# Sharing the construction of the source one-hot rows between the Vector and Scalar engines in the adjacency-building loop

A Trainium2 kernel in raw Bass, reviewed for correctness before it was run.

## The reference

~~~python
import numpy as np
import jax
import jax.numpy as jnp
def _softmax(x, axis=-1):
    return jax.nn.softmax(x, axis=axis)
def _gelu(x):
    return jax.nn.gelu(x, approximate=True)
def _silu(x):
    return jax.nn.silu(x)
def _sigmoid(x):
    return jax.nn.sigmoid(x)
def _layernorm(x, axis=-1, eps=1e-05):
    m = jnp.mean(x, axis=axis, keepdims=True)
    v = jnp.var(x, axis=axis, keepdims=True)
    return (x - m) / jnp.sqrt(v + eps)
def _scatter_add(tgt, idx, src, axis=0):
    return tgt.at[idx].add(src)
def _segment_sum(src, seg, n):
    return jax.ops.segment_sum(src, seg, n)
kernel_name = 'mk_gnn_resnorm_d2_gnn_r32_2c7373'
def setup_inputs(seed: int=0):
    np.random.seed(seed)
    _w = jnp.asarray
    def _rec_inputs():
        import jax
        import jax.numpy as jnp
        _gk = jax.random.key(seed)
        x = -0.0002117 + 1 * jax.random.normal(jax.random.fold_in(_gk, 1), (3125, 256), jnp.float32)
        src = jax.random.randint(jax.random.fold_in(_gk, 2), (50000,), 0, 3125, jnp.int32)
        dst = jnp.minimum((3125 * jax.random.uniform(jax.random.fold_in(_gk, 3), (50000,)) ** 2.0).astype(jnp.int32), 99999)
        _o = jnp.argsort(dst, stable=True)
        src = src[_o]
        dst = dst[_o]
        edge_attr_3 = -1.09012e-05 + 0.99985 * jax.random.normal(jax.random.fold_in(_gk, 12), (50000, 3), jnp.float32)
        edge_weight = jax.random.uniform(jax.random.fold_in(_gk, 14), (50000,), jnp.float32, 0.0, 1)
        return (x, src, dst, edge_attr_3, edge_weight)
    x, src, dst, edge_attr_3, edge_weight = _rec_inputs()
    def _L0_gnn_setup():
        import jax, jax.numpy as jnp
        import numpy as np
        N_NODES = 3125
        NNZ = 100000
        DIM = 256
        HOPS = 3
        key = jax.random.key(seed)
        ks = jax.random.split(key, 8)
        m = jax.random.normal(ks[0], (N_NODES, DIM), dtype=jnp.float32)
        vals = jax.random.uniform(ks[1], (NNZ,), dtype=jnp.float32)
        scale = 1.0 / np.sqrt(DIM)
        Wn = jax.random.normal(ks[2], (HOPS, DIM, DIM), dtype=jnp.float32) * scale
        bn = jax.random.normal(ks[3], (HOPS, DIM), dtype=jnp.float32) * 0.01
        Ws = jax.random.normal(ks[4], (HOPS, DIM, DIM), dtype=jnp.float32) * scale
        bs = jax.random.normal(ks[5], (HOPS, DIM), dtype=jnp.float32) * 0.01
        rows = jax.random.randint(ks[6], (NNZ,), 0, N_NODES, dtype=jnp.int64)
        cols = jax.random.randint(ks[7], (NNZ,), 0, N_NODES, dtype=jnp.int64)
        return {'m': m, 'vals': vals, 'Wn': Wn, 'bn': bn, 'Ws': Ws, 'bs': bs, 'rows': rows, 'cols': cols}
    _L0_gnn_all = _L0_gnn_setup()
    _L0_gnn_in = {k: v for k, v in _L0_gnn_all.items() if k in ('Wn', 'bn', 'Ws', 'bs')}
    del _L0_gnn_all
    def _L1_gnn_setup():
        import jax, jax.numpy as jnp
        import numpy as np
        N = 50000
        E = 12500
        IN = 256
        H = 8
        D = 32
        EF = 3
        key = jax.random.key(seed)
        ks = jax.random.split(key, 8)
        x = jax.random.normal(ks[0], (N, IN), dtype=jnp.float32)
        edge_index = jax.random.randint(ks[1], (2, E), 0, N, dtype=jnp.int64)
        edge_attr = jax.random.normal(ks[2], (E, EF), dtype=jnp.float32)
        W = jax.random.normal(ks[3], (H * D, IN), dtype=jnp.float32) * np.float32(np.sqrt(2.0 / (IN + H * D)))
        a_src = jax.random.normal(ks[4], (H, D), dtype=jnp.float32) * np.float32(np.sqrt(2.0 / (H + D)))
        a_dst = jax.random.normal(ks[5], (H, D), dtype=jnp.float32) * np.float32(np.sqrt(2.0 / (H + D)))
        edge_W = jax.random.normal(ks[6], (H * D, EF), dtype=jnp.float32) * np.float32(np.sqrt(2.0 / (EF + H * D)))
        edge_b = jnp.zeros((H * D,), dtype=jnp.float32)
        bias = jnp.zeros((H * D,), dtype=jnp.float32)
        return {'x': x, 'W': W, 'a_src': a_src, 'a_dst': a_dst, 'edge_W': edge_W, 'edge_b': edge_b, 'bias': bias, 'edge_attr': edge_attr, 'edge_index': edge_index}
    _L1_gnn_all = _L1_gnn_setup()
    _L1_gnn_in = {k: v for k, v in _L1_gnn_all.items() if k in ('W', 'a_src', 'a_dst', 'edge_W', 'edge_b', 'bias')}
    del _L1_gnn_all
    return {'x': x, 'src': src, 'dst': dst, 'edge_attr_3': edge_attr_3, 'edge_weight': edge_weight, 'L0_gnn_Wn': _L0_gnn_in['Wn'], 'L0_gnn_bn': _L0_gnn_in['bn'], 'L0_gnn_Ws': _L0_gnn_in['Ws'], 'L0_gnn_bs': _L0_gnn_in['bs'], 'L1_gnn_W': _L1_gnn_in['W'], 'L1_gnn_a_src': _L1_gnn_in['a_src'], 'L1_gnn_a_dst': _L1_gnn_in['a_dst'], 'L1_gnn_edge_W': _L1_gnn_in['edge_W'], 'L1_gnn_edge_b': _L1_gnn_in['edge_b'], 'L1_gnn_bias': _L1_gnn_in['bias']}
def reference(x, src, dst, edge_attr_3, edge_weight, L0_gnn_Wn, L0_gnn_bn, L0_gnn_Ws, L0_gnn_bs, L1_gnn_W, L1_gnn_a_src, L1_gnn_a_dst, L1_gnn_edge_W, L1_gnn_edge_b, L1_gnn_bias):
    import jax
    import jax.numpy as jnp
    def _L0_gnn_ref(m, vals, Wn, bn, Ws, bs, rows, cols):
        import jax, jax.numpy as jnp
        import numpy as np
        N_NODES = 3125
        NNZ = 100000
        DIM = 256
        HOPS = 3
        N = m.shape[0]
        hop_num = Wn.shape[0]
        H = m
        for i in range(hop_num):
            msg = H[cols] * vals[:, None]
            Hn = jax.ops.segment_sum(msg, rows, num_segments=N)
            Hn = Hn @ Wn[i].T + bn[i]
            Hs = H @ Ws[i].T + bs[i]
            H = Hn + Hs
            if i != hop_num - 1:
                H = jax.nn.elu(H)
        return H
    def _L1_gnn_ref(x, W, a_src, a_dst, edge_W, edge_b, bias, edge_attr, edge_index):
        import jax, jax.numpy as jnp
        import numpy as np
        N = 50000
        E = 12500
        IN = 256
        H = 8
        D = 32
        EF = 3
        n = x.shape[0]
        h = (x @ W.T).reshape(n, H, D)
        src, dst = (edge_index[0], edge_index[1])
        h_src = h[src]
        h_dst = h[dst]
        alpha = jnp.einsum('ehd,hd->eh', h_src, a_src) + jnp.einsum('ehd,hd->eh', h_dst, a_dst)
        enc = jax.nn.relu(edge_attr @ edge_W.T + edge_b).reshape(-1, H, D)
        alpha = alpha + jnp.sum(enc * h_dst, axis=-1)
        alpha = jnp.where(alpha >= 0, alpha, 0.2 * alpha)
        amax = jax.ops.segment_max(alpha, dst, num_segments=n)
        ex = jnp.exp(alpha - amax[dst])
        denom = jax.ops.segment_sum(ex, dst, num_segments=n)
        attn = ex / jnp.maximum(denom[dst], 1e-10)
        out = jax.ops.segment_sum(h_src * attn[..., None], dst, num_segments=n)
        return out.reshape(n, H * D) + bias
    edge_index = jnp.stack([src, dst])
    x = _layernorm(x + _L0_gnn_ref(x, edge_weight, L0_gnn_Wn, L0_gnn_bn, L0_gnn_Ws, L0_gnn_bs, src, dst), axis=-1)
    x = _layernorm(x + _L1_gnn_ref(x, L1_gnn_W, L1_gnn_a_src, L1_gnn_a_dst, L1_gnn_edge_W, L1_gnn_edge_b, L1_gnn_bias, edge_attr_3, edge_index), axis=-1)
    return x
_drawn_inputs = setup_inputs
def setup_inputs(seed=0):
    import zlib
    import numpy as np
    out = dict(_drawn_inputs(seed))
    spreads = {'L1_gnn_edge_b': (0.0, 0.8), 'L1_gnn_bias': (0.0, 0.1)}
    factors = {'edge_attr_3': 2.862,
     'L0_gnn_bn': 7.26,
     'L0_gnn_bs': 6.295,
     'L1_gnn_a_src': 3.332,
     'L1_gnn_a_dst': 8.0}
    for name, (base, spread) in spreads.items():
        noise = np.random.default_rng([zlib.crc32(name.encode()), seed]).standard_normal(out[name].shape)
        drawn = base * np.exp(spread * noise) if base else spread * noise
        out[name] = jnp.asarray(drawn.astype(out[name].dtype))
    for name, factor in factors.items():
        out[name] = (out[name] * factor).astype(out[name].dtype)
    return out
~~~

## The kernel before

This version passed the check below.

Parts that the change does not touch are left out, as marked.

~~~python
from contextlib import ExitStack
import numpy as np
import concourse.bass as bass
from concourse import mybir
F32 = mybir.dt.float32
BF16 = mybir.dt.bfloat16
I32 = mybir.dt.int32
ALU = mybir.AluOpType
ACT = mybir.ActivationFunctionType
X = mybir.AxisListType.X
P = 128
SHIFT = 7
N = 3125
D = 256
E = 50000
HOPS = 3
HEADS = 8
HD = D // HEADS
EF = 3
U = 8
NW = 26
USED = (N + P - 1) // P
FULLW = N // P
EC = 392
LAST = E - (P - 1) * EC
PADN = USED * P
GROUPS = EC // U
REC = 8
HX = D + HEADS
BIG = 1.0e38
EPS = 1e-5
HI = 32
LO = 16
SW = 256
SG = (N + SW - 1) // SW
NBK = USED * SG
NS = 720
STEPS = NS // U
TRASH = 8
DIG = 64
SEGS = 14
HS = SEGS // 2
SEGC = EC // SEGS
HN = HS * DIG
NC = 416
NCD = NC + 8
NB = NC // 16
LAG = 2
GC = 512
GW = GC // P
NG = (N + GC - 1) // GC
TAIL = N - (NG - 1) * GC
NT = USED * P
NA = 10
MID = 4
assert 0 < LAST < EC and EC % U == 0 and SEGS * SEGC == EC and SEGS % 2 == 0 and SEGC % MID == 0
assert NS % U == 0 and NS >= (P * EC + P * NBK) // P + 1
assert NC % 16 == 0 and NC % U == 0 and NC >= (E + USED * (P - 1)) // P
def build(nc, x, src, dst, edge_attr, edge_weight, Wn, bn, Ws, bs, W, a_src, a_dst, edge_W, edge_b, bias, out):
    with ExitStack() as ctx:
        def sb(name, shape, dt=F32, where=ctx):
            return where.enter_context(nc.sbuf_tensor(name, shape, dt))
        def sem(name):
            return ctx.enter_context(nc.semaphore(name))
        def dram(name, shape):
            return nc.dram_tensor(name, shape, F32, kind="Internal").ap()
        rows_pair = dram("rows_by_pair", [P * NS, REC])
        rows_low = dram("rows_by_low_digit", [P * EC, REC])
        rows_dst = dram("rows_by_dst", [P * NCD, REC])
        adj = dram("adjacency", [NBK + TRASH, P, SW])
        hh_dram = dram("gat_h", [NW * P, D])
        ss_dram = dram("gat_s_src", [NW * P, HEADS])
# ... lines 73 to 78 left out
        ones_b = sb("ones_b", [P, P], BF16)
        ones = sb("ones", [P, P])
        mean_w = sb("mean_w", [P, P])
        iota_f = sb("iota_f", [P, NS])
        iota_b = sb("iota_b", [P, P], BF16)
        lane_f = sb("lane_f", [P, 1])
# ... lines 85 to 90 left out
        place = sb("place", [P, 2, EC], I32)
        block_row = sb("block_row", [1, NS], I32)
        win_late = sb("win_late", [1, NC + U], I32)
        win_next = sb("win_next", [1, NC + U], I32)
        rec = sb("rec", [P, NCD, REC])
        digits = sb("digits", [P, 2 * EC + 3 * MID * SEGS + 6 * DIG + 4 * 2 * HN])
        def carve(at, shape, dt=F32):
            n = int(np.prod(shape)) * (2 if dt == BF16 else 4) // 4
            v = digits[:, at:at + n]
            if dt != F32:
# ... lines 101 to 120 left out
        TERMS = 2 * P + LO + 1
# ... lines 122 to 131 left out
        x_in = sb("x_in", [P, USED, D], F32, sort)
        zeros = sb("zeros", [P, NS * REC], F32, sort)
        iota_i = sb("iota_i", [P, NS], I32, sort)
        lane_i = sb("lane_i", [P, 1], I32, sort)
        tri = sb("tri", [P, P], F32, sort)
# ... lines 137 to 147 left out
        valid = sb("valid", [HI, LO], F32, sort)
        ends_b = sb("ends_b", [HI, LO], F32, sort)
        table0 = sb("table0", [HI, LO], F32, sort)
        table = sb("table", [HI, 2, LO], F32, sort)
        small = sb("small", [HI, 2], F32, sort)
        passed = sb("passed", [HI, NS], F32, sort)
        rank = sb("rank", [P, U], F32, sort)
        pos_i = sb("pos_i", [P, 3, U], I32, sort)
        wraw = sb("wraw", [P, 2, D], F32, sort)
        a_cols = sb("a_cols", [P, 2, 2], F32, sort)
        b_cols = sb("b_cols", [P, 2, HOPS, 2], F32, sort)
        headmask = sb("headmask", [P, P // HD], F32, sort)
        a_blocks = sb("a_blocks", [P, 2, 2 * HEADS], F32, sort)
        ew4 = sb("ew4", [4, D], F32, sort)
        ew_parts = sb("ew_parts", [4, 3, D], BF16, sort)
        sort.close()
        hcur = sb("hcur", [P, USED, D])
        xT = hcur[:, :, :].rearrange("p w d -> p (w d)").rearrange("p (q n) -> p q n", q=2)
        acc = sb("acc", [P, NW, HX])
        work = ExitStack()
        recs_pair = sb("recs_pair", [P, NS, REC], F32, work)
        low_i = sb("low_i", [P, NS], I32, work)
        dlo = sb("dlo", [P, NS], F32, work)
        slo = sb("slo", [P, NS], F32, work)
        bucket = sb("bucket", [P, NS], F32, work)
        same = sb("same", [P, NS + U], F32, work)
        to_row = sb("to_row", [1, 2, NS], F32, work)
        rhot = sb("rhot", [P, 2, U, SW], F32, work)
        lhot = sb("lhot", [P, 2, U, P], F32, work)
        lw = sb("lw", [P, 2, U, P], F32, work)
        merged = sb("merged", [P, U, SW], F32, work)
        work.close()
        ht_t = sb("ht", [P, 2 * NC * HEADS])
        ht = ht_t[:, 0:2 * NT].rearrange("p (q n) -> p q n", q=2)
        x0 = sb("x0", [P, NW, HX])
        s_src = sb("s_src", [P, NW, HEADS])
        hops = ExitStack()
        a_t = sb("a_t", [P, NA, GC], F32, hops)
        zt = sb("zt", [P, 2, GC], F32, hops)
        et = sb("et", [P, 2, GC], F32, hops)
        ex_col = sb("ex_col", [HI, 1], F32, hops)
        started = sb("started", [HI, NC], F32, hops)
        hops.close()
        fst = sb("fst", [P, U, 40], BF16)
        lo_s = sb("lo_s", [P, NC + U])
        lo_si = sb("lo_si", [P, NC], I32)
        alT_t = sb("alT", [P, (NC + 2 * U) * REC])
        stgT = sb("stgT", [P, 2, 2 * D])
        onehot = sb("onehot", [P, 4, P])
        val = sb("val", [P, 4, HX])
        onehotb = sb("onehotb", [P, 4, P], BF16)
        stat = sb("stat", [P, NW, 4])
        ends = sb("ends", [P, NB, 4])
        cin = sb("cin", [P, NB, 2])
        g_even, g_odd = acc[:, 0:USED, 0:D], x0[:, 0:USED, 0:D]
        s_sb = digits[:, 0:NC * HEADS].rearrange("p (c h) -> p c h", h=HEADS)
# ... lines 204 to 223 left out
        bank = [ctx.enter_context(nc.psum_tensor(f"bank{i}", [P, 512], F32)) for i in range(8)]
# ... lines 225 to 254 left out
        s_bks = sem("bucket_step")
        s_lo = sem("los_ready")
        s_dg = sem("digit_step")
        s_doh = sem("digit_onehot_built")
# ... lines 259 to 261 left out
        s_pre = sem("digit_prefix_added")
        s_pick = sem("digit_prefix_read")
        s_rk = sem("digit_rank_taken")
        s_place = sem("digit_places_ready")
        s_ex = sem("window_starts_turned")
        s_exc = sem("window_starts_stored")
        s_win = sem("windows_counted")
        s_low = sem("records_scattered_by_low_digit")
        s_lowb = sem("records_by_low_digit_read_back")
        s_fine = sem("records_scattered_by_dst")
        s_dback = sem("records_by_dst_read_back")
        s_small = sem("small_weights_loaded")
        s_w = sem("weight_block_loaded")
        s_wT_pe = sem("weight_transposed")
        s_wT = sem("weight_stored")
        s_blk = sem("a_blocks_made")
        s_split = sem("parts_split")
        s_xz = sem("x_tail_cleared")
        s_x = sem("x_loaded")
        s_xt = sem("x_transposed")
        s_xT = sem("x_transpose_stored")
        s_l = sem("dst_onehot_made")
        s_lw = sem("dst_onehot_weighted")
        s_r = sem("src_onehot_made")
        s_bmm = sem("step_block_summed")
        s_mrg = sem("step_block_merged")
        s_st = [sem(f"block_stored{i}") for i in range(U)]
        s_a = [sem(f"adjacency_loaded{i}") for i in range(NA)]
        s_amm = sem("adjacency_multiplied")
        s_act = sem("elu_parts")
        s_em = sem("elu_exp_less_1")
        s_free = sem("sums_read")
        s_htz = sem("ht_tail_cleared")
        s_ht = sem("ht_done")
        s_gm = sem("g_multiplied")
        s_G = sem("g_stored")
        s_res = sem("residual_summed")
        s_mean = sem("means_summed")
        s_dev = sem("mean_removed")
        s_sq = sem("deviations_squared")
        s_var = sem("variances_summed")
        s_std = sem("layer_norm_root")
        s_rstd = sem("layer_norm_reciprocal")
        s_x0z = sem("x0_tail_cleared")
        s_lin = sem("window_projected")
        s_kept = sem("h_kept")
        s_xb = sem("x1_turned_back")
        s_x1 = sem("x1_stored")
        s_hst = sem("h_stored")
# ... lines 311 to 357 left out
        def windows(engine, row, c, n):
            return nc.values_load_multi_w_load_instructions(
                row[0:1, bass.ds(c, n)], engines=(engine,), min_val=0, max_val=NW - 1,
                skip_runtime_bounds_check_because="a count of the USED windows, less one")[1]
        def split(eng, parts, full, sem_, q):
# ... lines 363 to 376 left out
        def _(sp):
# ... lines 378 to 399 left out
            sp.dma_start(ew4[EF:EF + 1, :], edge_b.rearrange("(a o) -> a o", a=1)).then_inc(s_small, 16)
            sp.dma_start(bias_b[:, :], bias.rearrange("(a o) -> a o", a=1).broadcast_to([P, D])).then_inc(s_small, 16)
            sp.wait_ge(s_xz, 1)
            sp.dma_start(x_in[0:N - FULLW * P, FULLW, :], x[FULLW * P:N, :]).then_inc(s_x, 16)
# ... lines 404 to 466 left out
        def _(pool):
            pool.memset(identf[:, :], 0.0).then_inc(s_lane, 1)
            pool.memset(ones[:, :], 1.0).then_inc(s_lane, 1)
            pool.iota(iota_i[:, :], [[1, NS]], base=0, channel_multiplier=0).then_inc(s_lane, 1)
            pool.iota(lane_i[:, :], [[1, 1]], base=0, channel_multiplier=1).then_inc(s_lane, 1)
            pool.iota(order_i[:, :], [[1, EC]], base=0, channel_multiplier=EC).then_inc(s_lane, 1)
# ... lines 473 to 541 left out
        RANK_OPS = 2 * SEGC + 2 + 4 * SEGC + 2
# ... lines 543 to 547 left out
        def _(pe):
# ... lines 549 to 563 left out
            pe.matmul(bank[2][0:HI, 0:LO], identf[0:HI, 0:HI], table0[:, :], start=True, stop=False,
                      skip_group_check=True).then_inc(s_seed, 1)
            def spread(t, s, n, cold):
                h, rows = bank[3 + s][0:HI, :], bank[5 + s]
                if not cold:
# ... lines 569 to 635 left out
            def dst_windows():
# ... lines 637 to 639 left out
                pe.wait_ge(s_exc, 2)
                pe.matmul(bank[7][0:1, 0:NC], ones[0:USED, 0:1], started[0:USED, :], start=True, stop=True).then_inc(s_win, 1)
                yield
            for _ in digit_ranks(0):
# ... lines 644 to 665 left out
                        i = pe.transpose(bank[3 + k % 2][:, b * D + a * P:b * D + (a + 1) * P],
                                         x_in[:, w + a, b * P:(b + 1) * P], identf[:, :])
                i.then_inc(s_xt, 1)
            def g_multiply(k, w):
                n = k * USED + w
                if n >= 2:
                    pe.wait_ge(s_G, n - 1)
                h = xT if k == 0 else ht
                for b in range(2):
                    i = pe.matmul(bank[4 + n % 2][:, 0:D], h[:, b, w * P:(w + 1) * P], wT[:, 2 * k, b, :], start=b == 0,
                                  stop=b == 1)
                i.then_inc(s_gm, 1)
            pe.wait_ge(s_xT, len(ahead_x))
            for w in range(USED):
                g_multiply(0, w)
            pe.wait_ge(s_pas, SG)
            for b in range(2):
                pe.matmul(bank[2 * b][:, 0:NS // 2], ones[0:USED, :], passed[0:USED, b * NS // 2:(b + 1) * NS // 2],
                          start=True, stop=True).then_inc(s_bk, 1)
            def step_blocks(t, p, cold):
                pe.wait_ge(s_r, t + 1)
                for j in range(U):
                    s = t * U + j
                    pe.wait_ge(s_lw, s + 1)
                    if not (cold and p == 0 and j < 4):
                        pe.wait_ge(s_mrg, s - 3)
                    pe.matmul(bank[j % 4][:, 0:SW], lw[:, p, j, :], rhot[:, p, j, :], start=True, stop=True).then_inc(s_bmm, 1)
            pe.wait_ge(s_bks, 2)
            step_blocks(0, 0, True)
            step_blocks(1, 1, True)
            with pe.Fori(1, STEPS // 2) as t:
                step_blocks(2 * t, 0, False)
                step_blocks(2 * t + 1, 1, False)
            pe.wait_ge(s_mrg, NS)
            pe.wait_ge(s_G, USED)
            side = dst_windows()
            def means(g):
                pe.wait_ge(s_res, 2 * g + 2)
                for b in range(2):
                    i = pe.matmul(bank[6][:, 0:width(g)], mean_w[:, :], zt[:, b, 0:width(g)], start=b == 0, stop=b == 1)
                i.then_inc(s_mean, 1)
            def variances(g):
                pe.wait_ge(s_sq, 2 * g + 2)
                for b in range(2):
                    i = pe.matmul(bank[7][:, 0:width(g)], mean_w[:, :], et[:, b, 0:width(g)], start=b == 0, stop=b == 1)
                i.then_inc(s_var, 1)
            def project(w):
                pe.wait_ge(s_ht, NG * (HOPS - 1) + w // GW + 1)
                if w >= 2:
# ... lines 715 to 719 left out
            def behind(k, g, w):
# ... lines 721 to 727 left out
                if (g >= 0 and k < HOPS - 1 or g < 0 and k > 0) and w >= 8 and w % 3 == 2:
                    a, b = (k, g) if g >= 0 else (k - 1, NG - 1)
                    if w // 3 - 2 < len(group_windows(b)):
                        pe.wait_ge(s_ht, NG * a + b + 1)
                        g_multiply(a + 1, GW * b + w // 3 - 2)
            def hop(k, g):
# ... lines 734 to 740 left out
                if k:
                    pe.wait_ge(s_ht, NG * (k - 1) + g + 1)
                h = ht if k else xT
                for b in range(2):
                    for a in range(2):
# ... lines 746 to 783 left out
            def score(t, first):
                ws = windows(mybir.EngineType.PE, win_next, t * U, U) if not first else (
                    (None, *windows(mybir.EngineType.PE, win_next, 1, U - 1)))
                for j in range(U):
# ... lines 788 to 800 left out
                    if j % 4 == 1:
                        transpose_features(2 * t + j // 4 + 1, 1 - j // 4)
            def look_up(n, j, w, cold):
                pe.wait_ge(s_ohb, n + 1)
                if not cold:
# ... lines 806 to 821 left out
            for i, (b, n) in enumerate(2 * quads):
                if i >= 2:
                    pe.wait_ge(s_alTs, i - 1)
                a = (s_sb if i < len(quads) else sde).rearrange("p c h -> p (c h)")
                for q in range(n):
                    t = pe.transpose(bank[i % 2][:, q * P:(q + 1) * P], a[:, (b + q) * P:(b + q + 1) * P], identf[:, :])
# ... lines 828 to 835 left out
            def attend(t, first):
                for j in range(U):
# ... lines 838 to 840 left out
                    pe.wait_ge(s_oneh, n + 1)
                    if not (first and j < 4):
                        pe.wait_ge(s_add, n - 3)
                    pe.matmul(bank[4 + j % 4][:, 0:HX], onehot[:, j % 4, :], val[:, j % 4, :], start=True,
# ... lines 845 to 849 left out
        def _(act):
            act.wait_ge(s_seed, 1)
            nc.scalar.copy(table[:, 0, :], bank[2][0:HI, 0:LO]).then_inc(s_tab, 1)
            def stage(c, j):
                nc.scalar.copy(kst[:, j:j + 4], key_f[:, bass.ds(c, 4)]).then_inc(s_kst, 1)
            stage(0, 0)
            stage(4, 4)
# ... lines 857 to 860 left out
            def step(t, last=False):
                for j in range(U):
# ... lines 863 to 866 left out
                    if j % 2:
                        act.wait_ge(s_upd, U // 2 * t + j // 2 + 1)
                        nc.scalar.copy(table[:, (j // 2 + 1) % 2, :], bank[2][0:HI, 0:LO]).then_inc(s_tab, 1)
                    if j % 4 == 1 and not (last and j == 5):
                        store_hiT(2 * t + j // 4 + 1, 1 - j // 4)
            store_hiT(0, 0)
            step(0)
            with act.Fori(1, GROUPS - 1) as t:
                step(t)
            step(GROUPS - 1, True)
            for m in range(2 * HOPS + 1):
                act.wait_ge(s_wT_pe, m + 1)
                o = wT[:, m, :, :] if m < 2 * HOPS else w1T[:, :, 0:D]
                nc.scalar.copy(o, bank[m % 2][:, :].rearrange("p (a o) -> p a o", a=2)).then_inc(s_wT, 1)
            nc.scalar.copy(w1T[:, :, D:], bank[2][:, 0:4 * HEADS].rearrange("p (a o) -> p a o", a=2)).then_inc(s_wT, 1)
            for k, (w, n) in enumerate(ahead_x):
                act.wait_ge(s_xt, k + 1)
                nc.scalar.copy(xT[:, :, w * P:(w + n) * P],
                               bank[3 + k % 2][:, :].rearrange("p (q e) -> p q e", q=2)[:, :, 0:n * P]).then_inc(s_xT, 1)
            def store_g(k, w):
                n = k * USED + w
                act.wait_ge(s_gm, n + 1)
                nc.scalar.copy((g_even, g_odd)[k % 2][:, w, :], bank[4 + n % 2][:, 0:D]).then_inc(s_G, 1)
            for w in range(USED):
                store_g(0, w)
            def weigh(t, p, cold):
                act.wait_ge(s_l, t + 1)
                if not cold:
                    act.wait_ge(s_bmm, U * t - U)
                for j in range(U):
                    nc.scalar.activation(lw[:, p, j, :], lhot[:, p, j, :], ACT.Copy,
                                         scale=recs_pair[:, bass.ds(t * U + j, 1), 2]).then_inc(s_lw, 1)
            weigh(0, 0, True)
            weigh(1, 1, True)
            with act.Fori(1, STEPS // 2) as t:
                weigh(2 * t, 0, False)
                weigh(2 * t + 1, 1, False)
            for k in range(HOPS):
                for g in range(NG):
                    n = k * NG + g
                    wide = width(g)
                    sums = [bank[2 * (n % 2) + b][:, 0:wide] for b in range(2)]
                    if k < HOPS - 1:
                        act.wait_ge(s_amm, USED * (n + 1))
                        if n:
                            act.wait_ge(s_ht, n)
                        for b in range(2):
                            nc.scalar.activation(et[:, b, 0:wide], sums[b], ACT.Exp, bias=bcol[:, k, b:b + 1]).then_inc(s_act, 1)
                        for b in range(2):
                            i = nc.scalar.activation(zt[:, b, 0:wide], sums[b], ACT.Identity, bias=bcol[:, k, b:b + 1])
                        i.then_inc(s_free, 1)
                        for w in group_windows(g):
                            if k == 1 and w == 0:
                                act.wait_ge(s_amm, USED * NG)
                            store_g(k + 1, w)
                    else:
                        for b in range(2):
                            act.wait_ge(s_dev, 2 * g + b + 1)
                            nc.scalar.activation(et[:, b, 0:wide], zt[:, b, 0:wide], ACT.Square).then_inc(s_sq, 1)
                        act.wait_ge(s_var, g + 1)
                        nc.scalar.activation(et[:, 0, 0:wide], bank[7][:, 0:wide], ACT.Sqrt, bias=eps_c[:, 0:1]).then_inc(s_std, 1)
                        for w in group_windows(g):
                            act.wait_ge(s_lin, w + 1)
# ... lines 930 to 941 left out
            def stage_recs(c, j):
                e = rec[:, bass.ds(c, 4), 2:8].bitcast(BF16)
                nc.scalar.copy(fst[:, j:j + 4, 36], lo_s[:, bass.ds(c, 4)]).then_inc(s_fsl, 1)
                for a in range(3):
                    i = nc.scalar.copy(fst[:, j:j + 4, 12 * a:12 * a + 12].rearrange("p c (b f) -> p c b f", b=3),
                                       e[:, :, 4 * a:4 * a + 4].unsqueeze(2).broadcast_to([P, 4, 3, 4]))
                i.then_inc(s_fst, 1)
            stage_recs(0, 0)
            stage_recs(4, 4)
            def keep_s_dst(n, j):
                act.wait_ge(s_hd_, n + 1)
                act.nop(nofuse=True)
                nc.scalar.copy(sde[:, bass.ds(n, 1), :].rearrange("p c h -> p (c h)"),
                               bank[6 + j % 2][:, D:HX]).then_inc(s_sde, 1)
            def store_features(g, s):
                act.wait_ge(s_eaT, g + 1)
                nc.scalar.copy(eaT[:, s, :], bank[s][0:36, 0:2 * P].bitcast(BF16)).then_inc(s_eaTs, 1)
            def score(t):
                for j in range(U):
                    n = t * U + j
                    act.wait_ge(s_enc, n + 1)
                    if not (isinstance(t, int) and j < 4):
                        act.wait_ge(s_prod, n - 3)
                    nc.scalar.activation(encr[:, j % 4, :], bank[4 + j % 2][:, 0:D], ACT.Relu).then_inc(s_relu, 1)
                    if not (isinstance(t, int) and j == 0):
                        keep_s_dst(n - 1, (j - 1) % U)
                    if j % 4 == 2:
# ... lines 969 to 1002 left out
        def _(dve):
# ... lines 1004 to 1009 left out
            dve.wait_ge(s_lane, 8)
            v.tensor_copy(iota_f[:, :], iota_i[:, :]).then_inc(s_const, 1)
            v.tensor_copy(identb[:, :], identf[:, :]).then_inc(s_const, 1)
            v.memset(key_f[:, EC:EC + U], 0.0).then_inc(s_const, 1)
# ... lines 1014 to 1032 left out
            v.tensor_tensor(ohhi[:, :, :], hi_f[:, :].unsqueeze(2).broadcast_to([P, EC, HI]),
                            iota_f[:, 0:HI].unsqueeze(1).broadcast_to([P, EC, HI]), ALU.is_equal).then_inc(s_oh, 1)
            v.tensor_tensor(ohlo[:, :, :], lo_f[:, :].unsqueeze(2).broadcast_to([P, EC, LO]),
                            iota_f[:, 0:LO].unsqueeze(1).broadcast_to([P, EC, LO]), ALU.is_equal).then_inc(s_oh, 1)
            v.scalar_tensor_tensor(out=key_f[:, 0:EC], in0=hi_f[:, :], scalar=float(LO), in1=lo_f[:, :], op0=ALU.mult,
                                   op1=ALU.add).then_inc(s_keys, 1)
# ... lines 1039 to 1069 left out
            def ranks(t, first):
                for q in range(2):
# ... lines 1072 to 1082 left out
                    v.tensor_tensor(terms[:, :, 2 * P:2 * P + LO],
                                    bank[7 * q][:, 0:4 * LO].rearrange("p (c n) -> p c n", c=4),
                                    ohlo[:, bass.ds(t * U + 4 * q, 4), :], ALU.mult).then_inc(s_eq, 1)
                    dve.wait_ge(s_eq, 5 * (2 * t + q + 1))
                    v.tensor_reduce(rank[:, 4 * q:4 * q + 4], terms[:, :, 2 * P:TERMS], X, ALU.add).then_inc(s_rank, 1)
# ... lines 1088 to 1097 left out
            with dve.Fori(1, GROUPS) as t:
                ranks(t, False)
            v.tensor_copy(iota_b[:, :], iota_f[:, 0:P]).then_inc(s_blk, 1)
            v.tensor_copy(lane_f[:, :], lane_i[:, :]).then_inc(s_blk, 1)
            v.tensor_copy(below_b[:, :], triu[:, :]).then_inc(s_dg, 1)
            v.tensor_tensor(rest_b[:, :], ones[:, :], triu[:, :], ALU.subtract).then_inc(s_dg, 1)
            v.memset(ones_b[:, :], 1.0).then_inc(s_dg, 1)
            def digit_onehot(n0, n, i, b):
                if n0 + n >= 4:
                    dve.wait_ge(s_drd, n0 + n - 3)
                v.tensor_tensor(oh[:, n % 4, :, :],
                                digit.rearrange("p (b s i) -> p b s i", b=2, s=HS)[:, b, :, i].unsqueeze(2)
                                .broadcast_to([P, HS, DIG]),
                                iota_f[:, 0:DIG].unsqueeze(1).broadcast_to([P, HS, DIG]), ALU.is_equal).then_inc(s_doh, 1)
            def digit_ranks(q, stride, to, begins, d):
                n0 = 4 * SEGC * q
# ... lines 1114 to 1131 left out
                v.tensor_tensor(seed.rearrange("p b g s -> p s (b g)"), summed,
                                begin[:, 1, :].unsqueeze(2).broadcast_to([P, DIG, SEGS]), ALU.add).then_inc(s_dseed, 1)
                yield
                yield
# ... lines 1136 to 1165 left out
            LOW_END = LOW0 + 16 + 3 * SEGC // MID
            DST0 = LOW_END + 2
            def low_begins():
                dve.wait_ge(s_dg, LOW0 + 6)
                v.tensor_tensor_scan(begin[:, 1, :], ones[:, 0:DIG], begin[:, 0, :], 0.0, ALU.mult, ALU.add).then_inc(s_dg, 1)
                dve.wait_ge(s_dg, LOW0 + 8)
                v.tensor_tensor(begin[:, 1, :], begin[:, 1, :], begin[:, 0, :], ALU.subtract).then_inc(s_dg, 1)
# ... lines 1173 to 1175 left out
            def window_begins():
# ... lines 1177 to 1186 left out
                dve.wait_ge(s_dg, d + 4)
                v.tensor_tensor_scan(begin[:, 2, HI:2 * HI], ones[:, 0:HI], begin[:, 3, 0:HI], 0.0, ALU.mult,
                                     ALU.add).then_inc(s_dg, 1)
                dve.wait_ge(s_dg, d + 5)
# ... lines 1191 to 1202 left out
            for _ in digit_ranks(0, EC, 1, low_begins, LOW0):
                pass
            v.tensor_scalar(passed[:, :], iota_f[0:HI, :], ends_b[:, 0:1], None, ALU.is_ge).then_inc(s_pas, 1)
            for j in range(1, SG):
                dve.wait_ge(s_pas, j)
                v.scalar_tensor_tensor(out=passed[:, :], in0=iota_f[0:HI, :], scalar=ends_b[:, j:j + 1], in1=passed[:, :],
                                       op0=ALU.is_ge, op1=ALU.add).then_inc(s_pas, 1)
            dve.wait_ge(s_small, 16 * 11)
            v.tensor_tensor(bcol[:, :, :], b_cols[:, 0, :, :], b_cols[:, 1, :, :], ALU.add).then_inc(s_blk, 1)
            v.memset(eps_c[:, :], EPS).then_inc(s_blk, 1)
            v.tensor_scalar(mean_w[:, :], ones[:, :], 1.0 / D, None, ALU.mult).then_inc(s_blk, 1)
            split(dve, [ew_parts[:, i, :] for i in range(3)], ew4[:, :], s_split, 0)
            v.tensor_reduce(headmask[:, :], identf[:, :].rearrange("p (b i) -> p b i", i=HD), X, ALU.add).then_inc(s_blk, 1)
            v.memset(a_blocks[:, :, :], 0.0).then_inc(s_blk, 1)
            dve.wait_ge(s_blk, 7)
            for i in range(2):
                for a in range(2):
                    c = HEADS * i + HEADS // 2 * a
                    v.tensor_scalar(a_blocks[:, a, c:c + HEADS // 2], headmask[:, :], a_cols[:, i, a:a + 1], None,
                                    ALU.mult).then_inc(s_blk, 1)
            dve.wait_ge(s_bk, 2)
            dve.wait_ge(s_back, 16)
            for b in range(2):
                v.tensor_copy(bucket[:, b * NS // 2:(b + 1) * NS // 2], bank[2 * b][:, 0:NS // 2]).then_inc(s_bks, 1)
            v.memset(to_row[:, 0, NS - 1:NS], 0.0).then_inc(s_bks, 1)
            v.memset(same[:, 0:1], 0.0).then_inc(s_lo, 1)
            v.memset(merged[:, U - 1, :], 0.0).then_inc(s_lo, 1)
            pair_i = recs_pair[:, :, :].bitcast(I32)
            v.tensor_scalar(low_i[:, :], pair_i[:, :, 1], P - 1, None, ALU.bitwise_and).then_inc(s_lo, 1)
            dve.wait_ge(s_lo, 3)
            v.tensor_copy(dlo[:, :], low_i[:, :]).then_inc(s_lo, 1)
            dve.wait_ge(s_lo, 4)
            v.tensor_scalar(low_i[:, :], pair_i[:, :, 0], SW - 1, None, ALU.bitwise_and).then_inc(s_lo, 1)
            dve.wait_ge(s_lo, 5)
            v.tensor_copy(slo[:, :], low_i[:, :]).then_inc(s_lo, 1)
            dve.wait_ge(s_bks, 3)
            v.tensor_tensor(same[:, 1:NS], bucket[:, 1:NS], bucket[:, 0:NS - 1], ALU.is_equal).then_inc(s_lo, 1)
            v.tensor_tensor(to_row[:, 0, 0:NS - 1], bucket[0:1, 0:NS - 1], bucket[0:1, 1:NS], ALU.not_equal).then_inc(s_bks, 1)
            eights = iota_f[0:1, 0:TRASH].unsqueeze(1).broadcast_to([1, NS // TRASH, TRASH])
            target = to_row[:, 1, :].rearrange("p (t j) -> p t j", j=TRASH)
            v.tensor_tensor(target, bucket[0:1, :].rearrange("p (t j) -> p t j", j=TRASH), eights,
                            ALU.subtract).then_inc(s_bks, 1)
            dve.wait_ge(s_bks, 5)
            v.scalar_tensor_tensor(out=to_row[:, 1, :], in0=to_row[:, 1, :], scalar=float(-NBK), in1=to_row[:, 0, :],
                                   op0=ALU.add, op1=ALU.mult).then_inc(s_bks, 1)
            dve.wait_ge(s_bks, 6)
            v.tensor_tensor(target, target, eights, ALU.add).then_inc(s_bks, 1)
            dve.wait_ge(s_bks, 7)
            v.tensor_scalar(block_row[:, :], to_row[:, 1, :], float(NBK), None, ALU.add).then_inc(s_bks, 1)
            def step_onehots(t, p, cold):
                if not cold:
                    dve.wait_ge(s_lw, U * t - U)
                v.tensor_tensor(lhot[:, p, :, :], dlo[:, bass.ds(t * U, U)].unsqueeze(2).broadcast_to([P, U, P]),
                                iota_f[:, 0:P].unsqueeze(1).broadcast_to([P, U, P]), ALU.is_equal).then_inc(s_l, 1)
                if not cold:
                    dve.wait_ge(s_bmm, U * t - U)
                v.tensor_tensor(rhot[:, p, :, :], slo[:, bass.ds(t * U, U)].unsqueeze(2).broadcast_to([P, U, SW]),
                                iota_f[:, 0:SW].unsqueeze(1).broadcast_to([P, U, SW]), ALU.is_equal).then_inc(s_r, 1)
            def merge(t, first=False):
                for j in range(U):
                    s = t * U + j
                    dve.wait_ge(s_bmm, s + 1)
                    if not first:
                        dve.wait_ge(s_st[j], 16 * t)
                    if not (first and j == 0):
                        dve.wait_ge(s_mrg, s)
                    v.scalar_tensor_tensor(out=merged[:, j, :], in0=merged[:, (j - 1) % U, :], scalar=same[:, bass.ds(s, 1)],
                                           in1=bank[j % 4][:, 0:SW], op0=ALU.mult, op1=ALU.add).then_inc(s_mrg, 1)
            dve.wait_ge(s_lo, 7)
            step_onehots(0, 0, True)
            step_onehots(1, 1, True)
            merge(0, True)
            with dve.Fori(1, STEPS // 2) as t:
                step_onehots(2 * t, 0, False)
                merge(2 * t - 1)
                step_onehots(2 * t + 1, 1, False)
                merge(2 * t)
            merge(STEPS - 1)
            def dst_ranks():
                dve.wait_ge(s_lowb, 16)
                v.tensor_scalar(place[:, 1, :], rec_i[:, 0:EC, 1], SHIFT - 1, None, ALU.logical_shift_right).then_inc(s_dg, 1)
                dve.wait_ge(s_dg, LOW_END + 1)
                v.tensor_copy(digit, place[:, 1, :]).then_inc(s_dg, 1)
                dve.wait_ge(s_dg, DST0)
                yield from digit_ranks(1, NCD, 0, window_begins, DST0)
                yield
                dve.wait_ge(s_ex, 1)
                v.tensor_copy(ex_col[:, :], bank[6][0:HI, 0:1]).then_inc(s_exc, 1)
                dve.wait_ge(s_exc, 1)
                v.tensor_scalar(started[:, :], iota_f[0:HI, 0:NC], ex_col[:, 0:1], None, ALU.is_ge).then_inc(s_exc, 1)
                yield
                dve.wait_ge(s_win, 1)
                v.tensor_scalar(win_next[:, 1:NC + 1], bank[7][0:1, 0:NC], -1.0, None, ALU.add).then_inc(s_exc, 1)
# ... lines 1296 to 1373 left out
            def score(t):
                for j in range(U):
# ... lines 1376 to 1380 left out
                    v.tensor_scalar(onehotb[:, j % 4, :], bank[2 + j % 2][:, 0:P // 2].bitcast(BF16), lane_f[:, 0:1], None,
                                    ALU.is_equal).then_inc(s_ohb, 1)
                    if not (cold and j < 2):
                        multiply(n - 2, (j - 2) % U)
# ... lines 1385 to 1415 left out
            dve.wait_ge(s_los, 6)
            v.tensor_copy(sde, lo_si[:, :].bitcast(F32).unsqueeze(2).broadcast_to([P, NC, HEADS])).then_inc(s_al, 1)
            K = dotT
            v.memset(brk3[:, :, 0:P + 1:P], 0.0).then_inc(s_scan, 1)
# ... lines 1420 to 1490 left out
            def sum_chunks(t):
# ... lines 1492 to 1495 left out
                for j in range(U):
# ... lines 1497 to 1500 left out
                    v.tensor_scalar(onehot[:, j % 4, :], iota_f[:, 0:P], lo_s[:, bass.ds(n, 1)], None,
                                    ALU.is_equal).then_inc(s_oneh, 1)
                    dve.wait_ge(s_g[j], 16 * (t + 1))
                    v.tensor_tensor(val[:, j % 4, 0:D].rearrange("p (h d) -> p h d", h=HEADS),
                                    gath[:, j, :].rearrange("p (h d) -> p h d", h=HEADS),
                                    s_sb[:, bass.ds(n, 1), :].rearrange("p c h -> p (c h)").unsqueeze(2)
                                    .broadcast_to([P, HEADS, HD]), ALU.mult).then_inc(s_val, 1)
                    if not (cold and j < LAG):
                        add(n - LAG, (j - LAG) % U, ws[j])
# ... lines 1510 to 1527 left out
            def divide(w):
                a = acc[:, bass.ds(w, 1), 0:D].rearrange("p c (h d) -> p (c h) d", h=HEADS)
                v.tensor_tensor(a, a, s_src[:, bass.ds(w, 1), :].rearrange("p c h -> p (c h)").unsqueeze(2)
                                .broadcast_to([P, HEADS, HD]), ALU.mult).then_inc(s_div, 1)
            def stats(w):
                dve.wait_ge(s_sum2, w + 1)
                v.bn_stats(x0[:, bass.ds(w, 1), 0:6].rearrange("p c d -> p (c d)"),
                           hcur[:, bass.ds(w, 1), :].rearrange("p c d -> p (c d)")).then_inc(s_bn, 1)
            for w in range(3):
                divide(w)
# ... lines 1538 to 1554 left out
_INS = ['x', 'src', 'dst', 'edge_attr_3', 'edge_weight', 'L0_gnn_Wn', 'L0_gnn_bn', 'L0_gnn_Ws', 'L0_gnn_bs',
        'L1_gnn_W', 'L1_gnn_a_src', 'L1_gnn_a_dst', 'L1_gnn_edge_W', 'L1_gnn_edge_b', 'L1_gnn_bias']
def kernel(**inputs):
# ... lines 1558 to 1561 left out
    for name in _INS:
        a = np.ascontiguousarray(inputs[name])
        arrays[f"in_{name}"] = a
        args.append(nc.dram_tensor(f"in_{name}", a.shape, mybir.dt.from_np(a.dtype), kind="ExternalInput").ap())
    out = nc.dram_tensor("out_0", (N, D), F32, kind="ExternalOutput").ap()
# ... lines 1567 to 1570 left out
~~~

## The change

The adjacency loop multiplies a weighted destination one-hot by a source one-hot for each of eight record columns per step, and the Vector engine builds all the source one-hots. The change leaves rows 0 to 4 (`RA = 5`) there and moves rows 5 to 7 to the Scalar engine. That engine forms `relu(1 - (iota - slo)^2)` with a Square and then a Relu, using a negated copy of the source digits, `slo_neg`, as the bias. Two new semaphores, `s_far` and `s_r2nd`, order the Square before the Relu and the Relu before the matmul.

~~~diff
--- before.py
+++ after.py
@@ -36,8 +36,9 @@
 NBK = USED * SG
 NS = 720
 STEPS = NS // U
 TRASH = 8
+RA = 5
 DIG = 64
 SEGS = 14
 HS = SEGS // 2
 SEGC = EC // SEGS
@@ -168,15 +169,17 @@
         recs_pair = sb("recs_pair", [P, NS, REC], F32, work)
         low_i = sb("low_i", [P, NS], I32, work)
         dlo = sb("dlo", [P, NS], F32, work)
         slo = sb("slo", [P, NS], F32, work)
+        slo_neg = sb("slo_neg", [P, NS], F32, work)
         bucket = sb("bucket", [P, NS], F32, work)
         same = sb("same", [P, NS + U], F32, work)
         to_row = sb("to_row", [1, 2, NS], F32, work)
         rhot = sb("rhot", [P, 2, U, SW], F32, work)
         lhot = sb("lhot", [P, 2, U, P], F32, work)
         lw = sb("lw", [P, 2, U, P], F32, work)
         merged = sb("merged", [P, U, SW], F32, work)
+        apart = sb("apart", [P, 2, SW], F32, work)
         work.close()
         ht_t = sb("ht", [P, 2 * NC * HEADS])
         ht = ht_t[:, 0:2 * NT].rearrange("p (q n) -> p q n", q=2)
         x0 = sb("x0", [P, NW, HX])
@@ -282,8 +285,10 @@
         s_xT = sem("x_transpose_stored")
         s_l = sem("dst_onehot_made")
         s_lw = sem("dst_onehot_weighted")
         s_r = sem("src_onehot_made")
+        s_far = sem("src_distance_squared")
+        s_r2nd = sem("src_onehot_clipped")
         s_bmm = sem("step_block_summed")
         s_mrg = sem("step_block_merged")
         s_st = [sem(f"block_stored{i}") for i in range(U)]
         s_a = [sem(f"adjacency_loaded{i}") for i in range(NA)]
@@ -686,8 +691,10 @@
                 pe.wait_ge(s_r, t + 1)
                 for j in range(U):
                     s = t * U + j
                     pe.wait_ge(s_lw, s + 1)
+                    if j >= RA:
+                        pe.wait_ge(s_r2nd, t * (U - RA) + j - RA + 1)
                     if not (cold and p == 0 and j < 4):
                         pe.wait_ge(s_mrg, s - 3)
                     pe.matmul(bank[j % 4][:, 0:SW], lw[:, p, j, :], rhot[:, p, j, :], start=True, stop=True).then_inc(s_bmm, 1)
             pe.wait_ge(s_bks, 2)
@@ -890,13 +897,22 @@
             for w in range(USED):
                 store_g(0, w)
             def weigh(t, p, cold):
                 act.wait_ge(s_l, t + 1)
-                if not cold:
+                if cold:
+                    act.wait_ge(s_lo, 8)
+                else:
                     act.wait_ge(s_bmm, U * t - U)
                 for j in range(U):
                     nc.scalar.activation(lw[:, p, j, :], lhot[:, p, j, :], ACT.Copy,
                                          scale=recs_pair[:, bass.ds(t * U + j, 1), 2]).then_inc(s_lw, 1)
+                    if j >= RA:
+                        n = t * (U - RA) + j - RA
+                        nc.scalar.activation(apart[:, j % 2, :], iota_f[:, 0:SW], ACT.Square,
+                                             bias=slo_neg[:, bass.ds(t * U + j, 1)]).then_inc(s_far, 1)
+                        act.wait_ge(s_far, n + 1)
+                        nc.scalar.activation(rhot[:, p, j, :], apart[:, j % 2, :], ACT.Relu, bias=ones[:, 0:1],
+                                             scale=-1.0).then_inc(s_r2nd, 1)
             weigh(0, 0, True)
             weigh(1, 1, True)
             with act.Fori(1, STEPS // 2) as t:
                 weigh(2 * t, 0, False)
@@ -1234,8 +1250,10 @@
             dve.wait_ge(s_lo, 4)
             v.tensor_scalar(low_i[:, :], pair_i[:, :, 0], SW - 1, None, ALU.bitwise_and).then_inc(s_lo, 1)
             dve.wait_ge(s_lo, 5)
             v.tensor_copy(slo[:, :], low_i[:, :]).then_inc(s_lo, 1)
+            dve.wait_ge(s_lo, 6)
+            v.tensor_scalar(slo_neg[:, :], slo[:, :], -1.0, None, ALU.mult).then_inc(s_lo, 1)
             dve.wait_ge(s_bks, 3)
             v.tensor_tensor(same[:, 1:NS], bucket[:, 1:NS], bucket[:, 0:NS - 1], ALU.is_equal).then_inc(s_lo, 1)
             v.tensor_tensor(to_row[:, 0, 0:NS - 1], bucket[0:1, 0:NS - 1], bucket[0:1, 1:NS], ALU.not_equal).then_inc(s_bks, 1)
             eights = iota_f[0:1, 0:TRASH].unsqueeze(1).broadcast_to([1, NS // TRASH, TRASH])
@@ -1255,10 +1273,10 @@
                 v.tensor_tensor(lhot[:, p, :, :], dlo[:, bass.ds(t * U, U)].unsqueeze(2).broadcast_to([P, U, P]),
                                 iota_f[:, 0:P].unsqueeze(1).broadcast_to([P, U, P]), ALU.is_equal).then_inc(s_l, 1)
                 if not cold:
                     dve.wait_ge(s_bmm, U * t - U)
-                v.tensor_tensor(rhot[:, p, :, :], slo[:, bass.ds(t * U, U)].unsqueeze(2).broadcast_to([P, U, SW]),
-                                iota_f[:, 0:SW].unsqueeze(1).broadcast_to([P, U, SW]), ALU.is_equal).then_inc(s_r, 1)
+                v.tensor_tensor(rhot[:, p, 0:RA, :], slo[:, bass.ds(t * U, RA)].unsqueeze(2).broadcast_to([P, RA, SW]),
+                                iota_f[:, 0:SW].unsqueeze(1).broadcast_to([P, RA, SW]), ALU.is_equal).then_inc(s_r, 1)
             def merge(t, first=False):
                 for j in range(U):
                     s = t * U + j
                     dve.wait_ge(s_bmm, s + 1)
@@ -1267,9 +1285,9 @@
                     if not (first and j == 0):
                         dve.wait_ge(s_mrg, s)
                     v.scalar_tensor_tensor(out=merged[:, j, :], in0=merged[:, (j - 1) % U, :], scalar=same[:, bass.ds(s, 1)],
                                            in1=bank[j % 4][:, 0:SW], op0=ALU.mult, op1=ALU.add).then_inc(s_mrg, 1)
-            dve.wait_ge(s_lo, 7)
+            dve.wait_ge(s_lo, 8)
             step_onehots(0, 0, True)
             step_onehots(1, 1, True)
             merge(0, True)
             with dve.Fori(1, STEPS // 2) as t:
~~~

## The check

The check is the build for the chip, then a run in the instruction-level simulator with its race detector on. The run must end, and the outputs must be finite and agree with the reference within bounds. The ways it can end:

A. it passes
B. a data race: two accesses to the same memory (SBUF, PSUM or DRAM) that nothing orders, a PSUM bank conflict among them
C. a semaphore race: a wait that different increments can meet, or an increment or clear that is not ordered with a wait and can change what the wait sees
D. deadlock or hang: instructions wait on each other for ever, whether the build finds the cycle, the simulator stops, or the run times out
E. NaN or inf turns up in an output or on the way
F. wrong values: finite, but they differ from the reference by more than the check allows
G. a read of memory that was never written or still holds another tile's data, or an access out of bounds
H. the build refuses the kernel: no space, an operand or instruction that the hardware rules do not allow, or a check of the builder such as low-precision accumulation
I. the chip stops the program with an error

## The review, before the run

**`apart`, the place that deserves the least trust.** The Scalar engine is its only writer and reader. The read after write is closed by `act.wait_ge(s_far, n + 1)`, where `n = t*3 + j - 5`. Rows 5, 6 and 7 use slots 1, 0 and 1.
- Row 7 rewrites slot 1 after row 5's Relu. Row 6's `s_far` wait stands between them.
- Row 5 of step t+1 rewrites slot 1 right after row 7's Relu of step t, and no wait proves that Relu complete. `s_l >= t+2` and `s_bmm >= 8t` reach only older work.
- What remains is a write after a read on one in-order engine, with six `lw` activations between them. The Trainium skill's PSUM page calls the ScalarE queue strict FIFO, so the later write cannot overtake the read.
- Two Squares into one slot are ordered by `s_far`.
- A detector that demands a completion wait even here would report a race. The older code does wait in such a case: `dve.wait_ge(s_lo, 4)` precedes the rewrite of `low_i`. This is the main doubt.

**`rhot`.** The Vector engine writes rows 0:5 and the Scalar engine rows 5:8, so the bytes are disjoint.
- The matmul waits on `s_r` for the former and on `s_r2nd >= t*3 + j - 4` for the latter. At t=0, j=5 that is 1. At t=1, j=7 it is 6. At t=89, j=7 it is 270, the total of 90*3 increments.
- For reuse of parity p, `weigh` waits `s_bmm >= 8t - 8`, so every matmul through step t-2 is complete. That covers the previous use of the same parity.

**`slo_neg` and the `s_lo` counts.** The increments are now two memsets (1, 2), `low_i` (3), `dlo` (4), `low_i` (5), `slo` (6), `slo_neg` (7) and `same` (8).
- `slo_neg` is computed after `wait_ge(s_lo, 6)`.
- The cold `weigh` and the Vector engine before `step_onehots` both wait for 8.
- The waits at 3, 4 and 5 keep their meaning.

**Constants.** `iota_f` and `ones` were ready before the Vector engine raised `s_l`, and the Scalar engine waits on `s_l`.

**Deadlock.** `weigh(t)` needs `s_l` of t and matmuls through t-2. Matmuls of t need `weigh(t)` and the merge four columns back. `step_onehots(t)` needs `weigh(t-2)` and matmuls through t-2. Each edge goes to the same step or an earlier one, and within a step row 5's Relu does not wait on the PE. No cycle is found.

**Addresses.** `slo_neg` adds 2880 B and `apart` 2048 B per partition, so the work set grows from about 84 KB to 89 KB. With the visible persistent tensors, `hcur`, `acc` and an estimate for the hidden ones, the total is near 207,000 B, against about 212,800 usable. It should fit, though the estimate is not exact.

The shift also changes what overlays what.
- `zt`, `et` and `started` still land on `merged`, now on slots 0 to 6. They are written after adjacency loads that must follow the block stores.
- The `x0` tail now covers parts of `rhot` parity 0, rows 6 and 7. Its clear lies in hidden code. Any clear ordered after the last merge is safe, because that merge implies `s_bmm` and hence `s_r2nd`.
- `apart` lies beyond every later visible tensor in that region.
- Early Scalar writes over old sort buffers inherit the Vector engine's waits (`s_bk`, `s_back`) through `s_l`.

**Numerics.** Distances are integers up to 255 in magnitude, and their squares, at most 65025, are exact in fp32. The result is 1 at distance 0, 0 at distance ±1, and negative then clipped elsewhere. The row matches `is_equal`. The activation applies scale and bias before the function, so `scale=-1.0` with `bias=ones[:, 0:1]` gives `1 - d²`.

**Operands.** `bias=slo_neg[:, bass.ds(t * U + j, 1)]` is a [P,1] operand with a register offset, as the existing `scale=recs_pair[...]` already is. `slo[:, bass.ds(t*U, RA)]` reaches at most 712+5, below 720.

**Uninitialised reads.** All eight rows of each parity are written before their matmuls, so none is found.

Chances: A 64%, B 21%, C 1%, D 2%, E 1%, F 3%, G 2%, H 5%, I 1%.

Forecast: A.

## The result

The version failed with a data race.

~~~text
RaceCondition: Single-core race (core 0)
WRITE(apart) without proper synchronization with prior op READ(apart) which is Activation instruction #455, but this WRITE is only synchronized with Activation instructions through #454.
Prior Instruction I-12315 : ACT Activation wait:S[src_distance_squared]>=3 out=[dt.float32@rhot_set+1792:[[4096, 128], [1, 256]]] in=[dt.float32@apart_set+256:[[512, 128], [1, 256]], dt.float32@ones_set:[[128, 128], [1, 1]], -1, 0] func=ActivationFunctionType.Relu  update:S[src_onehot_clipped]++1
Current Instruction I-12324 : ACT Activation out=[dt.float32@apart_set+256:[[512, 128], [1, 256]]] in=[dt.float32@iota_f_set:[[720, 128], [1, 256]], dt.float32@slo_neg_set+13:[[720, 128], [1, 1]], 1, 0] func=ActivationFunctionType.Square  update:S[src_distance_squared]++1
~~~

## The repair

A later version passed the same check. Against the failing version:

~~~diff
--- before.py
+++ after.py
@@ -172,19 +172,19 @@
         slo = sb("slo", [P, NS], F32, work)
         slo_neg = sb("slo_neg", [P, NS], F32, work)
         bucket = sb("bucket", [P, NS], F32, work)
         same = sb("same", [P, NS + U], F32, work)
         to_row = sb("to_row", [1, 2, NS], F32, work)
         rhot = sb("rhot", [P, 2, U, SW], F32, work)
         lhot = sb("lhot", [P, 2, U, P], F32, work)
         lw = sb("lw", [P, 2, U, P], F32, work)
         merged = sb("merged", [P, U, SW], F32, work)
-        apart = sb("apart", [P, 2, SW], F32, work)
+        apart = sb("apart", [P, U - RA, SW], F32, work)
         work.close()
         ht_t = sb("ht", [P, 2 * NC * HEADS])
         ht = ht_t[:, 0:2 * NT].rearrange("p (q n) -> p q n", q=2)
         x0 = sb("x0", [P, NW, HX])
         s_src = sb("s_src", [P, NW, HEADS])
         hops = ExitStack()
         a_t = sb("a_t", [P, NA, GC], F32, hops)
         zt = sb("zt", [P, 2, GC], F32, hops)
         et = sb("et", [P, 2, GC], F32, hops)
@@ -901,22 +901,24 @@
                 if cold:
                     act.wait_ge(s_lo, 8)
                 else:
                     act.wait_ge(s_bmm, U * t - U)
                 for j in range(U):
                     nc.scalar.activation(lw[:, p, j, :], lhot[:, p, j, :], ACT.Copy,
                                          scale=recs_pair[:, bass.ds(t * U + j, 1), 2]).then_inc(s_lw, 1)
                     if j >= RA:
                         n = t * (U - RA) + j - RA
-                        nc.scalar.activation(apart[:, j % 2, :], iota_f[:, 0:SW], ACT.Square,
+                        if not (isinstance(t, int) and t == 0):
+                            act.wait_ge(s_r2nd, n - (U - RA) + 1)
+                        nc.scalar.activation(apart[:, j - RA, :], iota_f[:, 0:SW], ACT.Square,
                                              bias=slo_neg[:, bass.ds(t * U + j, 1)]).then_inc(s_far, 1)
                         act.wait_ge(s_far, n + 1)
-                        nc.scalar.activation(rhot[:, p, j, :], apart[:, j % 2, :], ACT.Relu, bias=ones[:, 0:1],
+                        nc.scalar.activation(rhot[:, p, j, :], apart[:, j - RA, :], ACT.Relu, bias=ones[:, 0:1],
                                              scale=-1.0).then_inc(s_r2nd, 1)
             weigh(0, 0, True)
             weigh(1, 1, True)
             with act.Fori(1, STEPS // 2) as t:
                 weigh(2 * t, 0, False)
                 weigh(2 * t + 1, 1, False)
             for k in range(HOPS):
                 for g in range(NG):
                     n = k * NG + g
~~~

## Which parts matter

Each of these was run through the same check:

- only the part of the repair at lines 181 to 181 (from `apart = sb("apart", [P, 2, SW], F32, work)`) of the failing version: failed with a data race, as before
- only the part of the repair at lines 910 to 913 (from `nc.scalar.activation(apart[:, j % 2, :], iota_f[:, 0:SW], ACT.Square,`) of the failing version: was refused by the build ("IndexError: index 2 for dimension 1 is out of range [0, 2) for [128, 2, 256]. Note bass does not support negative indexing. /   line 1587, in kernel: build(nc, *args, out) /   line 856, in build: @block.scalar")

## Why

**The fault.** The two-slot buffer `apart` is used again with no wait that proves its last reader has finished. The writer is `nc.scalar.activation(apart[:, j % 2, :], iota_f[:, 0:SW], ACT.Square,`. The reader is the Relu, which reads `apart[:, j % 2, :]` and writes `rhot[:, p, j, :]`.

Rows 5, 6 and 7 of each step use slots 1, 0 and 1. The next step starts at slot 1 again, because `j % 2` restarts with each step and three uses per step is an odd number. Row 5 of step t+1 is therefore the very next user of `apart` after row 7 of step t, in the same slot.

**Reading the message.** The prior instruction writes `rhot_set+1792`. Since 1792 = 7*256, this is row 7 of parity 0. It waits for `src_distance_squared` >= 3, that is n = 2, so it is the Relu of step 0, row 7. It reads `apart_set+256`, slot 1.

The current instruction takes its bias from `slo_neg_set+13`. Since 13 = 1*8 + 5, it is the Square of step 1, row 5, and it writes the same slot.

**What had been waited for.** The Relu's own wait, `act.wait_ge(s_far, n + 1)` with n = 2, proves the Square just before it. That matches "only synchronized with Activation instructions through #454", with the Relu being #455.

Between the Relu and the next Square, the Scalar engine waits only for `s_l` >= 2 and `s_lo` >= 8. The Vector engine raises both, and neither depends on that Relu. The six `lw` copies in between raise `s_lw`, which `weigh` does not wait on.

The gap is not limited to the first steps. In a warm step, `s_bmm` >= 8t - 8 covers matmuls through step t-2, and so Relus through step t-2. Row 7 of step t-1 stays open. The tool reported only the first case.

Row 7 rewriting slot 1 after row 5 of the same step was not the reported pair. Row 6's `s_far` wait names a Square issued after row 5's Relu, so in the detector's terms it covers that Relu.

**The repair.** `apart` becomes `[P, U - RA, SW]`, the slot becomes `j - RA`, and from step 1 on the Square is preceded by `act.wait_ge(s_r2nd, n - (U - RA) + 1)`. Each row now owns a slot whose previous reader is Relu n - 3. The wait asks for a count of n - 2, which that Relu supplies. For step 1, row 5, n = 3, so the wait is for 1: the Relu of step 0, row 5. This supplies a real completion order; it does not merely hide the access from the detector.

**What the part runs show.** The larger buffer alone still raced, since `j % 2` never touches the third slot. The index and wait alone were refused with "index 2 for dimension 1 is out of range [0, 2)". So the allocation is needed for the new index, and does nothing without it.

**What is not settled.** The new wait and the new index were not run apart.
- By the message's own accounting, three slots without the wait may already be ordered. The `s_far` waits would then name a Square issued after each slot's last reader (not run).
- Conversely, the repair's wait would be too weak for the old two slots. At step 1, row 5 it asks for 1, while the Relu of row 7 brings the count to 3.
- With two slots, `act.wait_ge(s_r2nd, n)` before row 5's Square from step 1 on would be the matching wait (not run).

## On a chip

Harm on a chip looks unlikely: the write follows the read on one engine with six `lw` activations between them, and the Trainium skill's PSUM page says the ScalarE queue is strict FIFO. No measurement of a ScalarE write after a read in SBUF is shown, so this is inference; if it did go wrong, row 7 of `rhot` would hold, in whole or in part, one-hots made from another record column's distances.

## The review in hindsight

The review found the exact pair, named it as the place of least trust, and then chose another letter. It wrote that "no wait proves that Relu complete", and the message says the same of #455.

The step that went wrong is the weight put on "What remains is a write after a read on one in-order engine", closed with "so the later write cannot overtake the read". That answers what the engine would do. The check asks what a wait proves, and the review, though it named this as its main doubt, forecast without support as if the detector credits queue order.

The printed code held the counter-evidence, and the review quoted it. `dve.wait_ge(s_lo, 4)` stands between the copy that reads `low_i` and the same engine's rewrite of it, and that version passed. The changed lines also wait on `s_far` for a dependency within the Scalar engine.

An open pair with such a precedent deserved the forecast, not 21%.

The counts for `s_r2nd`, `s_lo` and `rhot` reuse were sound, and no run contradicted them.

## What to carry to other kernels

When one engine both fills and drains a scratch buffer, check the write after the read like a dependency between engines: find the wait whose count proves that the last reader finished. Program order on an in-order queue did not satisfy the race detector here, even with six instructions between. Follow the slot index across the loop boundary: an odd number of uses per trip over two alternating slots indexed within the trip makes the last use of one trip and the first of the next meet in one slot. A wait on the producer's semaphore proves at most work up to that producer, not the consumer issued after it.
